# A change to a kernel

A Trainium2 kernel in raw Bass. Each change is traced through the code before it is run; then its result is given, and at the end why.

## The inputs

From the reference program:

~~~python
kernel_name = 'mk_macaron_d1_jaxref_r8_cf6bf5'
_drawn_inputs = setup_inputs
def setup_inputs(seed: int=0):
    np.random.seed(seed)
    _w = jnp.asarray
    def _L0_attn_setup():
        import jax, jax.numpy as jnp
        import numpy as np
        import math
        EMBED_DIM = 256
        NUM_HEADS = 16
        HEAD_DIM = EMBED_DIM // NUM_HEADS
        ROPE_BASE = 10000.0
        def apply_rope(x):
            B, S, H, D = x.shape
            half = D // 2
            positions = jnp.arange(S, dtype=x.dtype)
            inv_freq = 1.0 / ROPE_BASE ** (jnp.arange(0, D, 2, dtype=x.dtype) / D)
            angles = positions[:, None] * inv_freq[None, :]
            sin = jnp.sin(angles)[None, :, None, :]
            cos = jnp.cos(angles)[None, :, None, :]
            x1, x2 = (x[..., :half], x[..., half:])
            return jnp.concatenate([x1 * cos - x2 * sin, x1 * sin + x2 * cos], axis=-1)
        key = jax.random.key(seed)
        ks = jax.random.split(key, 5)
        B, S, E = (2, 256, EMBED_DIM)
        scale = 1.0 / math.sqrt(E)
        return {'x': jax.random.normal(ks[0], (B, S, E), dtype=jnp.float32), 'wq': jax.random.normal(ks[1], (E, E), dtype=jnp.float32) * scale, 'wk': jax.random.normal(ks[2], (E, E), dtype=jnp.float32) * scale, 'wv': jax.random.normal(ks[3], (E, E), dtype=jnp.float32) * scale, 'wo': jax.random.normal(ks[4], (E, E), dtype=jnp.float32) * scale}
    _L0_attn_in = _L0_attn_setup()
    def _L0_ffn_setup():
        import jax, jax.numpy as jnp
        import numpy as np
        D_MODEL = 256
        D_EXPERT = 1024
        EPS = 1e-08
        def ternary_quant(w):
            scale = jnp.mean(jnp.abs(w)) + EPS
            q = jnp.clip(jnp.round(w / scale), -1.0, 1.0) * scale
            return w + jax.lax.stop_gradient(q - w)
        key = jax.random.key(seed)
        k_x, k_up, k_gate, k_down = jax.random.split(key, 4)
        std_in = 1.0 / np.sqrt(D_MODEL)
        std_exp = 1.0 / np.sqrt(D_EXPERT)
        return {'x': jax.random.normal(k_x, (4, 256, D_MODEL), dtype=jnp.float32), 'W_up': jax.random.normal(k_up, (D_EXPERT, D_MODEL), dtype=jnp.float32) * std_in, 'W_gate': jax.random.normal(k_gate, (D_EXPERT, D_MODEL), dtype=jnp.float32) * std_in, 'W_down': jax.random.normal(k_down, (D_MODEL, D_EXPERT), dtype=jnp.float32) * std_exp}
    _L0_ffn_in = _L0_ffn_setup()
    _d = {'L0_attn_x': _L0_attn_in['x'], 'L0_attn_wq': _L0_attn_in['wq'], 'L0_attn_wk': _L0_attn_in['wk'], 'L0_attn_wv': _L0_attn_in['wv'], 'L0_attn_wo': _L0_attn_in['wo'], 'L0_ffn_W_up': _L0_ffn_in['W_up'], 'L0_ffn_W_gate': _L0_ffn_in['W_gate'], 'L0_ffn_W_down': _L0_ffn_in['W_down']}
    _x0 = _d['L0_attn_x']
    _d['L0_attn_x'] = jax.random.normal(jax.random.fold_in(jax.random.key(seed), 1), (16, 256, 256), dtype=_x0.dtype)
    del _x0
    return _d
def setup_inputs(seed=0):
    import zlib
    import numpy as np
    out = dict(_drawn_inputs(seed))
    spreads = {}
    factors = {}
    for name, (base, spread) in spreads.items():
        noise = np.random.default_rng([zlib.crc32(name.encode()), seed]).standard_normal(out[name].shape)
        drawn = base * np.exp(spread * noise) if base else spread * noise
        out[name] = jnp.asarray(drawn.astype(out[name].dtype))
    for name, factor in factors.items():
        out[name] = (out[name] * factor).astype(out[name].dtype)
    return out
~~~

## The kernel

This version passes the check below. Parts that the changes do not touch are left out, as marked.

~~~python
from contextlib import ExitStack
import numpy as np
import concourse.bass as bass
from concourse import mybir
ALU = mybir.AluOpType
ACT = mybir.ActivationFunctionType
AX = mybir.AxisListType
F32 = mybir.dt.float32
F16 = mybir.dt.float16
BF16 = mybir.dt.bfloat16
I32 = mybir.dt.int32
RMAX = bass.bass_isa.ReduceOp.max
RADD = bass.bass_isa.ReduceOp.add
P = 128
NBATCH = 16
SEQ = 256
E = 256
HID = 1024
HEADS = 16
HD = E // HEADS
NT = SEQ // P
NC = E // P
W = NT * E
CHUNKS = HID // P
ROUNDS = CHUNKS // 2
SLOTS = HEADS // 2
STK = 4 * HD
VW = 2 * HD + 1
X_SCALE = 2.0 ** 11
W_SCALE = 2.0 ** 14
Q_SCALE = 2.0 ** 6
QKV_OUT = Q_SCALE / (X_SCALE * W_SCALE)
LN_EPS = 1e-5
QUANT_EPS = 1e-8
MASKED = -1.5 * 2.0 ** 127
MISC = [
# ... lines 37 to 40 left out
STACK_DVE = ("stack_k0", "stack_q0", "stack_q1")
PE_SLOT = ["scores", "product_v", "misc_a", "transpose_0", "up", "gate", "transpose_1", "misc_b",
           "down"]
PE_OTHER = {
# ... lines 45 to 48 left out
ACT_SLOT = ["misc_a", "prob_hi_0", "tanh", "exps_0", "prob_hi_1", "exps_1", "misc_b", "hidden_hi"]
ACT_OTHER = {
# ... lines 51 to 57 left out
ACT_EXTRA = {
    (3, "hidden_hi"): "rope_hi_0", (4, "hidden_hi"): "rope_hi_1",
}
DVE_SLOT = ["row_max", "pv_inverse", "exp_biases", "pv_add", "misc_a", "pv_scale", "silu", "hidden",
            "prob_lo_1", "misc_b"]
DVE_OTHER = {
# ... lines 64 to 68 left out
DVE_EXTRA = {
# ... lines 70 to 76 left out
POOL_SLOT = [
# ... lines 78 to 86 left out
FIRST_STEP = -1
LOOP_FROM, LOOP_TO = 4, 14
LAST_STEP = NBATCH + 3
def live(b):
    return 0 <= b < NBATCH
def misc_before(t, name):
    index = [m[0] for m in MISC].index(name)
    done = sum(live(u - lag) for u in range(FIRST_STEP, t) for _, _, _, lag in MISC)
    return done + sum(live(t - lag) for _, _, _, lag in MISC[:index])
def misc_through(t, name):
    return misc_before(t, name) + 1
def misc_uses(slot, place):
    return [(name, lag) for name, s, p, lag in MISC if (s, p) == (slot, place)]
def rounds_before(t, slot):
    done = sum(ROUNDS * (live(u) + live(u - 3)) for u in range(0, t))
    return done + (min(slot, ROUNDS) * live(t)) + (max(slot - ROUNDS, 0) * live(t - 3))
class Step:
    def __init__(self, first, i=None):
        self.first, self.i = first, i
        self.parity = first % 2
    def live(self, lag):
        return live(self.first - lag)
    def at(self, count, least=1):
        a = count(self.first)
        if self.i is None:
            return max(a, 0)
        slope = count(self.first + 2) - a
        assert count(self.first + 4) - a == 2 * slope and a >= least
        return self.i * slope + a
def run_steps(engine, body, before={}):
    for t in range(FIRST_STEP, LOOP_FROM):
        if t in before:
            before[t]()
        body(Step(t))
    with engine.Fori(0, (LOOP_TO - LOOP_FROM) // 2) as i:
        body(Step(LOOP_FROM, i))
        body(Step(LOOP_FROM + 1, i))
    for t in range(LOOP_TO, LAST_STEP + 1):
        body(Step(t))
def macaron_kernel(nc, x, wqkvo, w_up_t, w_gate_t, w_down_t, ident, mask, rope_cos, rope_sin, out):
    with ExitStack() as ctx:
        def sb(name, shape, dt=F32):
            return ctx.enter_context(nc.sbuf_tensor(name, shape, dt))
        def ps(name, shape, dt=F32):
            return ctx.enter_context(nc.psum_tensor(name, shape, dt))
        def sem(name):
            return ctx.enter_context(nc.semaphore(name))
        ident_f = sb("ident_f", [P, P])
        ident_h = sb("ident_h", [P, P], F16)
        ident_b = sb("ident_b", [P, P], BF16)
        mask_f = sb("mask_f", [P, 2 * P])
        mask_b = sb("mask_b", [P, 2 * P], BF16)
        cos = sb("cos", [P, NT, 2 * E])
        sin = sb("sin", [P, NT, 2 * E])
        raw_up = sb("raw_up", [P, NC * HID])
        raw_gate = sb("raw_gate", [P, NC * HID])
        raw_down = sb("raw_down", [P, CHUNKS * E])
        raw_w = sb("raw_w", [P, NC, 4, E])
        tern_up = sb("tern_up", [P, NC, HID], F16)
        tern_gate = sb("tern_gate", [P, NC, HID], F16)
        tern_down = sb("tern_down", [P, CHUNKS, E], F16)
        below = sb("below", [P, NC * HID], F16)
        w_hi = sb("w_hi", [P, NC, 4, E], F16)
        w_lo = sb("w_lo", [P, NC, 4, E], F16)
        w_absmax = sb("w_absmax", [P, NC * 4])
        w_max = sb("w_max", [P, 4])
        w_max_all = sb("w_max_all", [P, 4])
        w_pow = sb("w_pow", [P, 4])
        w_inv = sb("w_inv", [P, 4])
        w_mul = sb("w_mul", [P, 4])
        abs_sum = sb("abs_sum", [P, 4])
        abs_sum_all = sb("abs_sum_all", [P, 4])
        tern_scale = sb("tern_scale", [P, 4])
        thr_hi = sb("thr_hi", [P, 4])
        thr_lo = sb("thr_lo", [P, 4])
        scale_prod = sb("scale_prod", [P, 4])
        tanh_scale = sb("tanh_scale", [P, 1])
        down_scale = sb("down_scale", [P, 1])
        exp_scale = sb("exp_scale", [P, 1])
        neg_exp_scale = sb("neg_exp_scale", [P, 1])
        proj_scale = sb("proj_scale", [P, 1])
        minus_half = sb("minus_half", [P, NT])
        xs = sb("xs", [P, NBATCH * W])
        stats = {k: sb(f"stats{k}", [P, NT, 6]) for k in (1, 2, 3)}
        mv = {k: sb(f"mv{k}", [P, NT, 2]) for k in (1, 2, 3)}
        var_s = {k: sb(f"var_s{k}", [P, NT]) for k in (1, 2, 3)}
        rstd = {k: sb(f"rstd{k}", [P, NT]) for k in (1, 2, 3)}
        centred = {k: sb(f"centred{k}", [P, NT, E]) for k in (1, 2)}
        xhat = {k: sb(f"xhat{k}", [P, NT, E]) for k in (1, 2, 3)}
        xt_hi = {k: sb(f"xt_hi{k}", [P, NC, SEQ], F16) for k in (1, 2, 3)}
        xt_lo = {k: sb(f"xt_lo{k}", [P, NC, SEQ], F16) for k in (1, 2, 3)}
        tanh_b = sb("tanh_b", [P, 512])
        silu_b = sb("silu_b", [P, 512])
        hid = sb("hid", [P, 2, 512])
        hid_h = sb("hid_h", [P, 2, 2, SEQ], F16)
        hid_l = sb("hid_l", [P, 2, 2, SEQ], F16)
        qk_rows = sb("qk_rows", [P, NT, 2 * E])
        rope_c = sb("rope_c", [P, NT, 2 * E])
        rope_s = sb("rope_s", [P, NT, 2 * E])
        rope_r = sb("rope_r", [P, NT, 2 * E])
        q_row = sb("q_row", [P, NT, HEADS, 4, HD], F16)
        k_row = sb("k_row", [P, NT, HEADS, 4, HD], F16)
        q_stk = sb("q_stk", [P, 2, SLOTS, SEQ], F16)
        k_stk = sb("k_stk", [P, 2, SLOTS, SEQ], F16)
        v_row = sb("v_row", [P, 2, NT * HEADS, VW], F16)
        neg_max = sb("neg_max", [P, 4])
        exp_bias = sb("exp_bias", [P, 4])
        prob = sb("prob", [P, 2, 2, 384])
        prob_t = sb("prob_t", [P, 2, 384])
        prob_h = sb("prob_h", [P, 2, 2, 384], F16)
        prob_l = sb("prob_l", [P, 2, 2, 384], F16)
        inv_sum = sb("inv_sum", [P, NT, 2, 1])
        pv_sum = sb("pv_sum", [P, NT, 2, HD])
        attn = sb("attn", [P, NT, E])
        attn_h = sb("attn_h", [P, NC, SEQ], F16)
        attn_l = sb("attn_l", [P, NC, SEQ], F16)
        up_ps = ps("up_ps", [P, 512])
        gate_ps = ps("gate_ps", [P, 512])
        down_ps = ps("down_ps", [P, 512])
        score_ps = ps("score_ps", [P, 2, 512])
        probt_ps = ps("probt_ps", [P, 512])
        pv_ps = ps("pv_ps", [P, 512])
        misc_ps = ps("misc_ps", [P, 512])
        misc_h16 = misc_ps[:, :].bitcast(F16)
        x_loaded = [sem("x_even_loaded"), sem("x_odd_loaded")]
        up_loaded, gate_loaded, down_loaded = sem("up_loaded"), sem("gate_loaded"), sem("down_loaded")
        w_loaded, ident_loaded, mask_loaded = sem("w_loaded"), sem("ident_loaded"), sem("mask_loaded")
        rope_loaded, out_stored = sem("rope_loaded"), sem("out_stored")
        abs_done, abs_all, tern_done = sem("abs_done"), sem("abs_all"), sem("tern_done")
        wmax_done, wmax_all, split_done = sem("wmax_done"), sem("wmax_all"), sem("split_done")
        casts_done, ones_done = sem("casts_done"), sem("ones_done")
        scales_done, w_scales_done = sem("scales_done"), sem("w_scales_done")
        below_done = sem("below_done")
        misc_written, scores_done, probt_done = sem("misc_written"), sem("scores_done"), sem("probt_done")
        pv_done, up_done, gate_done = sem("pv_done"), sem("up_done"), sem("gate_done")
        down_done = sem("down_done")
        misc_taken = sem("misc_taken")
        stats_done = {k: sem(f"stats_done{k}") for k in (1, 2, 3)}
        mean_done = {k: sem(f"mean_done{k}") for k in (1, 2, 3)}
        var_done = {k: sem(f"var_done{k}") for k in (1, 2, 3)}
        rstd_done = {k: sem(f"rstd_done{k}") for k in (1, 2, 3)}
        centred_done = {k: sem(f"centred_done{k}") for k in (1, 2)}
        xhat_done = {k: sem(f"xhat_done{k}") for k in (1, 2, 3)}
        xt_hi_done = {k: sem(f"xt_hi_done{k}") for k in (1, 2, 3)}
        tanh_done, silu_done, hid_done = sem("tanh_done"), sem("silu_done"), sem("hid_done")
        hid_h_done, hid_l_done = sem("hid_h_done"), sem("hid_l_done")
        rope_mul_done = sem("rope_mul_done")
        rope_done, row_hi_done = sem("rope_done"), sem("row_hi_done")
        row_lo_done = [[sem(f"{m}_lo_done{tile}") for tile in range(NT)] for m in "qk"]
        v_hi_done = sem("v_hi_done")
        max_done, bias_done = sem("max_done"), sem("bias_done")
        exp_done = [sem("exp_done0"), sem("exp_done1")]
        prob_h_done, prob_t_done = sem("prob_h_done"), sem("prob_t_done")
        prob_l_done = [sem("prob_l_done0"), sem("prob_l_done1")]
        inv_done, pv_sum_done, attn_done = sem("inv_done"), sem("pv_sum_done"), sem("attn_done")
        attn_h_done = sem("attn_h_done")
        ffn1_added, ffn2_added = sem("ffn1_added"), sem("ffn2_added")
        def x_rows(st, lag, lo=0, n=W):
            return xs[:, bass.ds(st.at(lambda t: (t - lag) * W + lo, least=0), n)]
        def copy_stack(engine, st, name, lag, copy):
            tile = int(name[-1])
            stk = q_stk if name.startswith("stack_q") else k_stk
            engine.wait_ge(misc_written, st.at(lambda t: misc_through(t, name)))
            copy(stk[:, (st.first - lag) % 2, :, tile * P:(tile + 1) * P],
                 misc_h16[:, :].rearrange("p (s n) -> p s n", n=P)).then_inc(misc_taken, 1)
        def row_lo(engine, st, tile, m):
            if not st.live(1):
                return
            row, places = ((q_row, slice(1, 3)), (k_row, slice(1, 4, 2)))[m]
            r = rope_r[:, tile, :].rearrange("p (m h d) -> p m h d", m=2, d=HD)[:, m]
            engine.wait_ge(row_hi_done, st.at(lambda t: 4 * (t - 1) + 2 * tile + m + 1))
            engine.tensor_tensor(row[:, tile, :, places, :], r[:, :, None, :].to_broadcast([P, HEADS, 2, HD]),
                                 row[:, tile, :, 0:1, :].to_broadcast([P, HEADS, 2, HD]), ALU.subtract
                                 ).then_inc(row_lo_done[m][tile], 1)
        x_dram = x.rearrange("b (n p) e -> b p n e", p=P)
        out_dram = out.rearrange("b (n p) e -> b p n e", p=P)
        block = ctx.enter_context(nc.Block())
        @block.sync
        def _(sp):
            def rows(b):
                return xs[:, bass.ds(b * W, W)].rearrange("p (n e) -> p n e", n=NT)
            sp.dma_start(rows(0), x_dram[0]).then_inc(x_loaded[0], 16)
            sp.dma_start(raw_up[:, :], w_up_t).then_inc(up_loaded, 16)
            sp.dma_start(raw_down[:, :], w_down_t).then_inc(down_loaded, 16)
            sp.dma_start(rows(1), x_dram[1]).then_inc(x_loaded[1], 16)
            sp.dma_start(cos[:, :, :], rope_cos).then_inc(rope_loaded, 16)
            sp.dma_start(sin[:, :, :], rope_sin).then_inc(rope_loaded, 16)
            with sp.Fori(1, NBATCH // 2) as i:
                for b in range(2):
                    sp.wait_ge(x_loaded[b], i * 16)
                    sp.dma_start(xs[:, bass.ds(i * (2 * W) + b * W, W)].rearrange("p (n e) -> p n e", n=NT),
                                 x_dram[bass.ds(i * 2 + b, 1)].rearrange("o p n e -> (o p) n e")
                                 ).then_inc(x_loaded[b], 16)
            with sp.Fori(0, NBATCH) as b:
                sp.wait_ge(ffn2_added, b + 1)
                sp.dma_start(out_dram[bass.ds(b, 1)].rearrange("o p n e -> (o p) n e"),
                             xs[:, bass.ds(b * W, W)].rearrange("p (n e) -> p n e", n=NT)
                             ).then_inc(out_stored, 16)
            sp.wait_ge(out_stored, 16 * NBATCH)
        @block.tensor
        def _(pe):
            def split_product(dst, pairs, flags):
                for n, (lhs, rhs) in enumerate(pairs):
                    mm = pe.matmul(dst, lhs, rhs, start=flags and n == 0, stop=n == len(pairs) - 1,
                                   skip_group_check=True)
                return mm
            def three(a_hi, a_lo, b_hi, b_lo):
                return [(a_hi, b_hi), (a_hi, b_lo), (a_lo, b_hi)]
            def scores(st, s):
                pe.wait_ge(misc_taken, st.at(lambda t: misc_through(t - 1, "stack_k1")))
                par = st.parity
                for j in range(2):
                    pe.wait_ge(exp_done[j], st.at(lambda t: SLOTS * (t - 2) + s))
                    pe.matmul(score_ps[:, j, P:3 * P], ident_b[:, :], mask_b[:, :], start=True, stop=False,
                              skip_group_check=True)
                    q = q_stk[STK * j:STK * (j + 1), par, s, :]
                    k = k_stk[STK * j:STK * (j + 1), par, s, :]
                    pe.matmul(score_ps[:, j, 0:2 * P], q[:, P:2 * P], k[:, 0:2 * P], start=False, stop=True,
                              skip_group_check=True)
                    mm = pe.matmul(score_ps[:, j, 2 * P:3 * P], q[:, 0:P], k[:, 0:P], start=False, stop=True,
                                   skip_group_check=True)
                mm.then_inc(scores_done, 1)
            def pair_of(s, back):
                return (2, s - back) if s >= back else (3, s - back + SLOTS)
            def product_v(st, s):
                lag, pair = pair_of(s, 2)
                if not st.live(lag):
                    return
                for j in range(2):
                    pe.wait_ge(prob_l_done[j], st.at(lambda t: SLOTS * (t - lag) + pair + 1))
                pe.wait_ge(pv_sum_done, st.at(lambda t: SLOTS * (t - lag) + pair))
                v = v_row[:, (st.first - lag) % 2, :, :].rearrange("p (n h) w -> p n h w", n=NT)
                first = True
                for j in range(2):
                    h = 2 * pair + j
                    for tile, blocks in ((0, [(0, 0)]), (1, [(1, 0), (2, 1)])):
                        dst = pv_ps[:, (2 * tile + j) * VW:(2 * tile + j + 1) * VW]
                        for col, keys in blocks:
                            for part in (prob_h, prob_l):
                                mm = pe.matmul(dst, part[:, pair % 2, j, col * P:(col + 1) * P], v[:, keys, h, :],
                                               start=first, stop=True, skip_group_check=True)
                                first = False
                mm.then_inc(pv_done, 1)
            def transpose_probs(st, s, j):
                lag, pair = pair_of(s, 1)
                if not st.live(lag):
                    return
                pe.wait_ge(exp_done[j], st.at(lambda t: SLOTS * (t - lag) + pair + 1))
                if j == 0:
                    pe.wait_ge(prob_l_done[1], st.at(lambda t: SLOTS * (t - lag) + pair))
                else:
                    pe.wait_ge(prob_t_done, st.at(lambda t: SLOTS * (t - lag) + pair + 1))
                for n, col in enumerate((2, 0, 1)):
                    mm = pe.transpose(probt_ps[:, n * P:(n + 1) * P], prob[:, pair % 2, j, col * P:(col + 1) * P],
                                      ident_f[:, :])
                mm.then_inc(probt_done, 1)
            def up_gate(st, s, dst, tern, done, read):
                k, lag, r = (1, 0, s) if s < ROUNDS else (3, 3, s - ROUNDS)
                if not st.live(lag):
                    return
                if st.first == 0 and s == 0:
                    pe.wait_ge(tern_done, 1 if dst is up_ps else 2)
                pe.wait_ge(misc_taken, st.at(
                    lambda t: misc_through(t - 1, "norm1") if k == 1 else misc_through(t, "norm3")))
                pe.wait_ge(read, st.at(lambda t: rounds_before(t, s)))
                for m in range(2):
                    at = (2 * r + m) * P
                    pairs = [(tern[:, c, at:at + P], part[:, c, :]) for c in range(NC)
                             for part in (xt_hi[k], xt_lo[k])]
                    mm = split_product(dst[:, m * SEQ:(m + 1) * SEQ], pairs, m == 0)
                mm.then_inc(done, 1)
            def down(st, s):
                lag, r = [(4, 3), (0, 0), (0, 1), (0, 2), (0, 3), (3, 0), (3, 1), (3, 2)][s]
                if not st.live(lag):
                    return
                if st.first == 0 and s == 1:
                    pe.wait_ge(tern_done, 3)
                pe.wait_ge(hid_l_done, st.at(lambda t: rounds_before(t, s)))
                if r == 0:
                    if lag == 0:
                        pe.wait_ge(ffn2_added, st.at(lambda t: t - 3))
                    else:
                        pe.wait_ge(ffn1_added, st.at(lambda t: min(t + 1, NBATCH)))
                par = r % 2
                for tile in range(NT):
                    pairs = [(part[:, par, m, tile * P:(tile + 1) * P], tern_down[:, 2 * r + m, :])
                             for m in range(2) for part in (hid_h, hid_l)]
                    mm = split_product(down_ps[:, tile * E:(tile + 1) * E], pairs, r == 0 and tile == 0)
                mm.then_inc(down_done, 1)
            def transpose_rows(src):
                for c in range(NC):
                    for tile in range(NT):
                        mm = pe.transpose(misc_ps[:, c * SEQ + tile * P:c * SEQ + (tile + 1) * P],
                                          src[:, tile, c * P:(c + 1) * P], ident_f[:, :])
                return mm
            def misc(st, s, place):
                for name, lag in misc_uses(s, place):
                    if not st.live(lag):
                        continue
                    pe.wait_ge(misc_taken, st.at(lambda t: misc_before(t, name)))
                    if name.startswith("norm"):
                        k = int(name[-1])
                        pe.wait_ge(xhat_done[k], st.at(lambda t: t - lag + 1))
                        mm = transpose_rows(xhat[k])
                    elif name in ("qk0", "qk1"):
                        tile = int(name[-1])
                        pe.wait_ge(split_done, 8)
                        rows = slice(tile * P, (tile + 1) * P)
                        pairs = [p for c in range(NC) for p in three(
                            xt_hi[2][:, c, rows], xt_lo[2][:, c, rows],
# ... lines 397 to 399 left out
                    elif name == "v":
                        for tile in range(NT):
                            rows = slice(tile * P, (tile + 1) * P)
                            pairs = [p for c in range(NC) for p in three(
                                xt_hi[2][:, c, rows], xt_lo[2][:, c, rows], w_hi[:, c, 2, :], w_lo[:, c, 2, :])]
# ... lines 405 to 408 left out
                    elif name == "out_proj":
                        for tile in range(NT):
                            rows = slice(tile * P, (tile + 1) * P)
                            pairs = [p for c in range(NC) for p in three(
                                attn_h[:, c, rows], attn_l[:, c, rows], w_hi[:, c, 3, :], w_lo[:, c, 3, :])]
                            mm = split_product(misc_ps[:, tile * E:(tile + 1) * E], pairs, tile == 0)
                    else:
                        tile = int(name[-1])
                        row = q_row if name.startswith("stack_q") else k_row
                        pe.wait_ge(row_lo_done[int(row is k_row)][tile], st.at(lambda t: t - lag + 1))
                        for pair in range(SLOTS):
                            mm = pe.transpose(misc_h16[:, pair * P:(pair + 1) * P],
                                              row[:, tile, 2 * pair:2 * pair + 2, :, :].rearrange("p h s d -> p (h s d)"),
                                              ident_h[:, :])
# ... lines 423 to 443 left out
        def _(act):
            def set_up_loads():
                act.dma_start(ident_f[:, :], ident).then_inc(ident_loaded, 16)
                act.dma_start(raw_gate[:, :], w_gate_t).then_inc(gate_loaded, 16)
                act.dma_start(mask_f[:, :], mask).then_inc(mask_loaded, 16)
                act.dma_start(raw_w[:, :, :, :], wqkvo).then_inc(w_loaded, 16)
            def sum_weights():
                for n, (raw, junk, loaded) in enumerate((
                        (raw_up, tern_up, up_loaded), (raw_gate, tern_gate, gate_loaded))):
                    act.wait_ge(loaded, 16)
                    act.activation(junk[:, :, :].rearrange("p a b -> p (a b)"), raw[:, :], ACT.Abs,
                                   accum_out=abs_sum[:, n:n + 1]).then_inc(abs_done, 1)
            def split_misc(st, name, lag, dst, done):
                act.wait_ge(misc_written, st.at(lambda t: misc_through(t, name)))
                act.activation(dst[:, :, :].rearrange("p c n -> p (c n)"), misc_ps[:, :], ACT.Copy).then_inc(done, 1)
            def misc(st, s, place):
                for name, lag in misc_uses(s, place):
# ... lines 461 to 467 left out
                    elif name in ("qk0", "qk1"):
                        act.wait_ge(misc_written, st.at(lambda t: misc_through(t, name)))
                        act.activation(qk_rows[:, int(name[-1]), :], misc_ps[:, :], ACT.Copy).then_inc(misc_taken, 1)
                    elif name == "v":
                        act.wait_ge(ones_done, 1)
                        act.wait_ge(misc_written, st.at(lambda t: misc_through(t, name)))
                        act.activation(v_row[:, (st.first - lag) % 2, :, 0:HD],
                                       misc_ps[:, :].rearrange("p (m d) -> p m d", d=HD), ACT.Copy,
                                       scale=QKV_OUT).then_inc(v_hi_done, 1)
                    elif name.startswith("stack") and name not in STACK_DVE:
                        copy_stack(act, st, name, lag, lambda dst, src: act.activation(dst, src, ACT.Copy))
            def rope_hi(st, tile):
                if not st.live(1):
                    return
                act.wait_ge(rope_done, st.at(lambda t: 2 * (t - 1) + tile + 1))
                r = rope_r[:, tile, :].rearrange("p (m h d) -> p m h d", m=2, d=HD)
                for m, (row, places) in enumerate(((q_row, slice(0, 4, 3)), (k_row, slice(0, 4, 2)))):
                    dst = row[:, tile, :, places, :]
                    src = r[:, m, :, None, :].to_broadcast([P, HEADS, 2, HD])
                    act.activation(dst, src, ACT.Copy).then_inc(row_hi_done, 1)
            def prob_hi(st, s, j):
                lag, pair = (2, s - 1) if s else (3, SLOTS - 1)
                if not st.live(lag):
                    return
                act.wait_ge(probt_done, st.at(lambda t: 2 * (SLOTS * (t - lag) + pair) + j + 1))
                act.activation(prob_h[:, pair % 2, j, :], probt_ps[:, 0:384], ACT.Copy).then_inc(prob_h_done, 1)
                if j == 0:
                    act.wait_ge(prob_l_done[0], st.at(lambda t: SLOTS * (t - lag) + pair - 1))
                    act.activation(prob_t[:, pair % 2, :], probt_ps[:, 0:384], ACT.Copy).then_inc(prob_t_done, 1)
            def exps(st, s, j):
                act.wait_ge(bias_done, st.at(lambda t: SLOTS * (t - 2) + s + 1))
                act.activation(prob[:, s % 2, j, 0:256], score_ps[:, j, 0:256], ACT.Exp,
                               bias=exp_bias[:, j:j + 1], scale=exp_scale[:, :])
                act.activation(prob[:, s % 2, j, 256:384], score_ps[:, j, 256:384], ACT.Exp,
                               bias=exp_bias[:, 2 + j:3 + j], scale=exp_scale[:, :]).then_inc(exp_done[j], 1)
            def tanh(st, s):
                if not st.live(0 if s < ROUNDS else 3):
                    return
                act.wait_ge(up_done, st.at(lambda t: rounds_before(t, s) + 1))
                act.activation(tanh_b[:, :], up_ps[:, :], ACT.Tanh, scale=tanh_scale[:, :]).then_inc(tanh_done, 1)
            def hidden_hi(st, s):
                if not st.live(0 if s < ROUNDS else 3):
                    return
                act.wait_ge(hid_done, st.at(lambda t: rounds_before(t, s) + 1))
                act.activation(hid_h[:, s % 2, :, :].rearrange("p m n -> p (m n)"), hid[:, s % 2, :],
                               ACT.Copy).then_inc(hid_h_done, 1)
# ... lines 514 to 532 left out
        def _(dve):
            def set_up_constants():
                dve.memset(minus_half[:, :], -0.5).then_inc(casts_done, 1)
                dve.memset(v_row[:, :, :, 2 * HD:VW], 1.0).then_inc(ones_done, 1)
            def set_up_casts():
                dve.wait_ge(ident_loaded, 16)
                dve.tensor_copy(ident_h[:, :], ident_f[:, :]).then_inc(casts_done, 1)
                dve.wait_ge(mask_loaded, 16)
                dve.tensor_copy(mask_b[:, :], mask_f[:, :]).then_inc(casts_done, 1)
                dve.tensor_copy(ident_b[:, :], ident_f[:, :]).then_inc(casts_done, 1)
            def set_up_ternary():
                def scales(m):
                    dve.tensor_scalar(tern_scale[:, m], abs_sum_all[:, m], 1.0 / (E * HID), QUANT_EPS,
                                      ALU.mult, ALU.add).then_inc(scales_done, 1)
                def thresholds(m):
                    dve.tensor_scalar(thr_hi[:, m], tern_scale[:, m], 0.5, None, ALU.mult).then_inc(scales_done, 1)
                    dve.tensor_scalar(thr_lo[:, m], tern_scale[:, m], -0.5, None, ALU.mult).then_inc(scales_done, 1)
                def ternary(n, raw, tern):
                    if n:
                        dve.wait_ge(tern_done, n)
                    dve.tensor_scalar(below[:, :], raw[:, :], thr_lo[:, n:n + 1], None, ALU.is_lt
                                      ).then_inc(below_done, 1)
                    dve.wait_ge(below_done, n + 1)
                    dve.scalar_tensor_tensor(out=tern[:, :, :].rearrange("p a b -> p (a b)"), in0=raw[:, :],
                                             scalar=thr_hi[:, n:n + 1], in1=below[:, :], op0=ALU.is_gt,
                                             op1=ALU.subtract).then_inc(tern_done, 1)
                dve.wait_ge(abs_all, 1)
                scales(slice(0, 2))
                dve.wait_ge(scales_done, 1)
                thresholds(slice(0, 2))
                dve.tensor_scalar(tanh_scale[:, :], tern_scale[:, 0:1], 0.5 / X_SCALE, None, ALU.mult
                                  ).then_inc(scales_done, 1)
# ... lines 565 to 572 left out
                dve.wait_ge(abs_all, 2)
                scales(slice(2, 3))
                dve.wait_ge(scales_done, 6)
                thresholds(slice(2, 3))
                dve.tensor_tensor(down_scale[:, :], scale_prod[:, 0:1], tern_scale[:, 2:3], ALU.mult
                                  ).then_inc(scales_done, 1)
                dve.wait_ge(scales_done, 9)
                ternary(2, raw_down, tern_down)
            def weight_maxima():
                dve.wait_ge(w_loaded, 16)
                dve.tensor_reduce(w_absmax[:, :], raw_w[:, :, :, :].rearrange("p c m e -> p (c m) e"), AX.X, ALU.max,
                                  apply_absolute_value=True).then_inc(w_scales_done, 1)
                dve.wait_ge(w_scales_done, 1)
                dve.tensor_tensor(w_max[:, :], w_absmax[:, 0:4], w_absmax[:, 4:8], ALU.max).then_inc(wmax_done, 1)
# ... lines 587 to 605 left out
            def split_weights_hi():
                for m in range(4):
                    dve.tensor_scalar(w_hi[:, :, m, :], raw_w[:, :, m, :], w_mul[:, m:m + 1], None, ALU.mult
                                      ).then_inc(split_done, 1)
            def split_weights_lo():
                for m in range(4):
                    dve.wait_ge(split_done, m + 1)
                    dve.scalar_tensor_tensor(out=w_lo[:, :, m, :], in0=raw_w[:, :, m, :], scalar=w_mul[:, m:m + 1],
                                             in1=w_hi[:, :, m, :], op0=ALU.mult, op1=ALU.subtract
                                             ).then_inc(split_done, 1)
            def wait_norm_rows(st, k, lag):
                if not st.live(lag):
                    return
                if k == 1:
                    dve.wait_ge(x_loaded[(st.first - lag) % 2], st.at(lambda t: 16 * ((t - lag) // 2) + 16))
                elif k == 2:
                    dve.wait_ge(ffn1_added, st.at(lambda t: t - lag + 1))
                else:
                    dve.wait_ge(misc_taken, st.at(lambda t: misc_through(t, "out_proj")))
            def norm_stats(st, k, lag):
                if st.live(lag):
                    for tile in range(NT):
                        dve.bn_stats(stats[k][:, tile, :], x_rows(st, lag, tile * E, E)).then_inc(stats_done[k], 1)
            def wait_stats(st, k, lag):
                if st.live(lag):
                    dve.wait_ge(stats_done[k], st.at(lambda t: 2 * (t - lag + 1)))
            def norm_mean(st, k, lag):
                if st.live(lag):
                    for tile in range(NT):
                        dve.bn_aggr(mv[k][:, tile, :], stats[k][:, tile, :]).then_inc(mean_done[k], 1)
            def norm_var(st, k, lag):
                if st.live(lag):
                    dve.wait_ge(mean_done[k], st.at(lambda t: 2 * (t - lag + 1)))
                    dve.tensor_scalar(var_s[k][:, :, None], mv[k][:, :, 1:2], X_SCALE ** -2, LN_EPS * X_SCALE ** -2,
                                      ALU.mult, ALU.add).then_inc(var_done[k], 1)
            def norm_apply(st, k, lag):
                if not st.live(lag):
                    return
                dve.wait_ge(rstd_done[k], st.at(lambda t: t - lag + 1))
                for tile in range(NT):
                    a = dve.tensor_scalar(xhat[k][:, tile, :], x_rows(st, lag, tile * E, E), mv[k][:, tile, 0:1],
                                          rstd[k][:, tile:tile + 1], ALU.subtract, ALU.mult)
                a.then_inc(xhat_done[k], 1)
            def add_residual(st, src, scale, lag, done):
                rows = x_rows(st, lag)
                return dve.scalar_tensor_tensor(out=rows, in0=src[:, :], scalar=scale[:, :], in1=x_rows(st, lag),
                                                op0=ALU.mult, op1=ALU.add).then_inc(done, 1)
            def ffn_added(st, s):
                lag, done = {1: (4, ffn2_added), 5: (0, ffn1_added)}[s]
                if not st.live(lag):
                    return
                dve.wait_ge(down_done, st.at(lambda t: rounds_before(t, s - 1)))
                add_residual(st, down_ps, down_scale, lag, done)
            def low_part(st, lag, dst, high, hi_done):
                dve.wait_ge(hi_done, st.at(lambda t: t - lag + 1))
                dve.tensor_tensor(dst[:, :, :].rearrange("p c n -> p (c n)"), misc_ps[:, :],
                                  high[:, :, :].rearrange("p c n -> p (c n)"), ALU.subtract).then_inc(misc_taken, 1)
            def misc(st, s, place):
                for name, lag in misc_uses(s, place):
# ... lines 665 to 673 left out
                    elif name == "v":
                        v = v_row[:, (st.first - lag) % 2, :, :]
                        dve.wait_ge(v_hi_done, st.at(lambda t: t - lag + 1))
                        dve.scalar_tensor_tensor(out=v[:, :, HD:2 * HD],
                                                 in0=misc_ps[:, :].rearrange("p (m d) -> p m d", d=HD),
                                                 scalar=QKV_OUT, in1=v[:, :, 0:HD], op0=ALU.mult,
                                                 op1=ALU.subtract).then_inc(misc_taken, 1)
                    elif name == "out_proj":
                        dve.wait_ge(misc_written, st.at(lambda t: misc_through(t, name)))
                        add_residual(st, misc_ps, proj_scale, lag, misc_taken)
            def row_max(st, s):
                dve.wait_ge(scores_done, st.at(lambda t: SLOTS * (t - 2) + s + 1))
                dve.tensor_reduce(neg_max[:, 0:2], score_ps[:, :, 0:256], AX.X, ALU.max, negate=True)
                dve.tensor_reduce(neg_max[:, 2:4], score_ps[:, :, 256:384], AX.X, ALU.max, negate=True
                                  ).then_inc(max_done, 1)
            def exp_biases(st, s):
                dve.wait_ge(max_done, st.at(lambda t: SLOTS * (t - 2) + s + 1))
                dve.tensor_scalar(exp_bias[:, :], neg_max[:, :], exp_scale[:, :], None, ALU.mult
                                  ).then_inc(bias_done, 1)
            def pv_parts(s):
                return (2, s - 2) if s >= 2 else (3, s - 2 + SLOTS)
            pv = pv_ps[:, 0:4 * VW].rearrange("p (n j w) -> p n j w", n=NT, j=2)
            def pv_inverse(st, s):
                lag, pair = pv_parts(s)
                if st.live(lag):
                    dve.wait_ge(pv_done, st.at(lambda t: SLOTS * (t - lag) + pair + 1))
                    dve.reciprocal(inv_sum[:, :, :, :], pv[:, :, :, 2 * HD:VW]).then_inc(inv_done, 1)
            def pv_add(st, s):
                lag, pair = pv_parts(s)
                if st.live(lag):
                    dve.wait_ge(pv_done, st.at(lambda t: SLOTS * (t - lag) + pair + 1))
                    dve.tensor_reduce(pv_sum[:, :, :, :].rearrange("p n j d -> p (n j) d"),
                                      pv_ps[:, 0:4 * VW].rearrange("p (m w) -> p m w", w=VW)[:, :, 0:2 * HD]
                                      .rearrange("p m (a d) -> p m d a", a=2), AX.X, ALU.add
                                      ).then_inc(pv_sum_done, 1)
            def pv_scale(st, s):
                lag, pair = pv_parts(s)
                if st.live(lag):
                    if pair == 0:
                        dve.wait_ge(attn_h_done, st.at(lambda t: t - lag))
                    dve.wait_ge(inv_done, st.at(lambda t: SLOTS * (t - lag) + pair + 1))
                    dve.wait_ge(pv_sum_done, st.at(lambda t: SLOTS * (t - lag) + pair + 1))
                    dve.tensor_tensor(attn[:, :, 2 * pair * HD:2 * (pair + 1) * HD]
                                      .rearrange("p n (j d) -> p n j d", j=2), pv_sum[:, :, :, :],
                                      inv_sum[:, :, :, :].to_broadcast([P, NT, 2, HD]), ALU.mult
                                      ).then_inc(attn_done, 1)
            def prob_lo_1(st, s):
                lag, pair = (2, s - 1) if s else (3, SLOTS - 1)
                if not st.live(lag):
                    return
                dve.wait_ge(prob_h_done, st.at(lambda t: 2 * (SLOTS * (t - lag) + pair + 1)))
                dve.tensor_tensor(prob_l[:, pair % 2, 1, :], probt_ps[:, 0:384], prob_h[:, pair % 2, 1, :],
                                  ALU.subtract).then_inc(prob_l_done[1], 1)
            def silu(st, s):
                if not st.live(0 if s < ROUNDS else 3):
                    return
                dve.wait_ge(tanh_done, st.at(lambda t: rounds_before(t, s) + 1))
                dve.scalar_tensor_tensor(out=silu_b[:, :], in0=tanh_b[:, :], scalar=1.0, in1=up_ps[:, :],
                                         op0=ALU.add, op1=ALU.mult).then_inc(silu_done, 1)
            def hidden(st, s):
                if not st.live(0 if s < ROUNDS else 3):
                    return
                dve.wait_ge(hid_l_done, st.at(lambda t: rounds_before(t, s) - 1))
                dve.wait_ge(gate_done, st.at(lambda t: rounds_before(t, s) + 1))
                dve.wait_ge(silu_done, st.at(lambda t: rounds_before(t, s) + 1))
                dve.scalar_tensor_tensor(out=hid[:, s % 2, :], in0=silu_b[:, :], scalar=0.25 / X_SCALE ** 2,
                                         in1=gate_ps[:, :], op0=ALU.mult, op1=ALU.mult).then_inc(hid_done, 1)
# ... lines 741 to 744 left out
            def step(st):
                for s in range(SLOTS):
                    for what in DVE_OTHER.get(s, DVE_SLOT):
                        for extra in DVE_EXTRA.get((s, what), []):
                            if extra == "ffn_added":
                                ffn_added(st, s)
                            elif extra.startswith("lo"):
                                row_lo(dve, st, int(extra[-2]), int(extra[-1]))
                            else:
                                k = int(extra[-1])
                                norm_parts[extra[:-2]](st, k, lag_of_norm[k])
                        if what in parts:
                            parts[what](st, s)
                        elif what.startswith("misc"):
                            misc(st, s, what[-1])
                        elif what.startswith("prob_lo_1"):
                            prob_lo_1(st, s)
                        elif what == "row_max" and st.live(2):
                            row_max(st, s)
                        elif what == "exp_biases" and st.live(2):
                            exp_biases(st, s)
                    if st.first == 0 and s < ROUNDS:
                        (weight_maxima, weight_powers, split_weights_hi, split_weights_lo)[s]()
            set_up_constants()
            run_steps(dve, step, before={0: set_up_ternary, 1: set_up_casts})
        @block.gpsimd
        def _(pool):
            def rstd_power(st, k, lag):
                if not st.live(lag):
                    return
                pool.wait_ge(var_done[k], st.at(lambda t: t - lag + 1))
                pool.tensor_tensor(rstd[k][:, :], var_s[k][:, :], minus_half[:, :], ALU.pow).then_inc(rstd_done[k], 1)
            def norm_apply(st, k, lag):
                if not st.live(lag):
                    return
                rows = x_rows(st, lag).rearrange("p (n e) -> p n e", n=NT)
                pool.tensor_tensor(centred[k][:, :, :], rows, mv[k][:, :, 0:1].to_broadcast([P, NT, E]), ALU.subtract
                                   ).then_inc(centred_done[k], 1)
                pool.wait_ge(centred_done[k], st.at(lambda t: t - lag + 1))
                pool.wait_ge(rstd_done[k], st.at(lambda t: t - lag + 1))
                pool.tensor_tensor(xhat[k][:, :, :], centred[k][:, :, :], rstd[k][:, :, None].to_broadcast([P, NT, E]),
                                   ALU.mult).then_inc(xhat_done[k], 1)
            def rope_mul(st, tile):
                if not st.live(1):
                    return
                if st.first == 1 and tile == 0:
                    pool.wait_ge(rope_loaded, 32)
                pool.wait_ge(misc_taken, st.at(lambda t: misc_through(t, f"qk{tile}")))
                pool.tensor_tensor(rope_c[:, tile, :], qk_rows[:, tile, :], cos[:, tile, :], ALU.mult)
                pool.tensor_tensor(rope_s[:, tile, :], qk_rows[:, tile, :], sin[:, tile, :], ALU.mult
                                   ).then_inc(rope_mul_done, 1)
            def rope_add(st, tile):
                if not st.live(1):
                    return
                pool.wait_ge(rope_mul_done, st.at(lambda t: 2 * (t - 1) + tile + 1))
                def halves(a):
                    return a[:, tile, :].rearrange("p (h a d) -> p h a d", a=2, d=HD // 2)
                pool.tensor_tensor(halves(rope_r), halves(rope_c), halves(rope_s)[:, :, ::-1, :], ALU.add
                                   ).then_inc(rope_done, 1)
            def prob_lo_0(st, s):
                lag, pair = (2, s - 1) if s else (3, SLOTS - 1)
                if not st.live(lag):
                    return
                pool.wait_ge(prob_t_done, st.at(lambda t: SLOTS * (t - lag) + pair + 1))
                pool.tensor_tensor(prob_l[:, pair % 2, 0, :], prob_t[:, pair % 2, :], prob_h[:, pair % 2, 0, :],
                                   ALU.subtract).then_inc(prob_l_done[0], 1)
            def hidden_lo(st, s):
                if not st.live(0 if s < ROUNDS else 3):
                    return
                pool.wait_ge(hid_h_done, st.at(lambda t: rounds_before(t, s) + 1))
                pool.tensor_tensor(hid_l[:, s % 2, :, :].rearrange("p m n -> p (m n)"), hid[:, s % 2, :],
                                   hid_h[:, s % 2, :, :].rearrange("p m n -> p (m n)"), ALU.subtract
                                   ).then_inc(hid_l_done, 1)
            def step(st):
                lag_of_norm = {1: -1, 2: 0, 3: 3}
                for s in range(SLOTS):
                    if st.first == 0 and s == 1:
                        max_all()
                    for what in POOL_SLOT[s]:
                        if what == "hidden_lo":
                            hidden_lo(st, s)
                        elif what == "prob_lo":
                            prob_lo_0(st, s)
                        elif what.startswith("mul"):
                            rope_mul(st, int(what[-1]))
                        elif what.startswith("add"):
                            rope_add(st, int(what[-1]))
                        elif what.startswith("lo"):
                            row_lo(pool, st, int(what[-2]), int(what[-1]))
                        elif what.startswith("pow"):
                            rstd_power(st, int(what[-1]), lag_of_norm[int(what[-1])])
                        elif what.startswith("apply"):
                            norm_apply(st, int(what[-1]), lag_of_norm[int(what[-1])])
            def sum_all():
                pool.wait_ge(abs_done, 2)
                pool.partition_all_reduce(abs_sum_all[:, 0:2], abs_sum[:, 0:2], P, RADD).then_inc(abs_all, 1)
                pool.wait_ge(abs_done, 3)
                pool.partition_all_reduce(abs_sum_all[:, 2:3], abs_sum[:, 2:3], P, RADD).then_inc(abs_all, 1)
            def max_all():
                pool.wait_ge(wmax_done, 1)
                pool.partition_all_reduce(w_max_all[:, :], w_max[:, :], P, RMAX).then_inc(wmax_all, 1)
            pool.wait_ge(casts_done, 1)
            run_steps(pool, step, before={0: sum_all})
def kernel(L0_attn_x, L0_attn_wq, L0_attn_wk, L0_attn_wv, L0_attn_wo, L0_ffn_W_up, L0_ffn_W_gate, L0_ffn_W_down):
    import concourse.bacc as bacc
    from concourse.bass_utils import run_bass_kernel_spmd
    def rows_to_partitions(a):
        a = np.ascontiguousarray(a)
        return np.ascontiguousarray(a.reshape(a.shape[0] // P, P, a.shape[1]).transpose(1, 0, 2).reshape(P, -1))
    wqkvo = np.stack([rows_to_partitions(w).reshape(P, NC, E)
                      for w in (L0_attn_wq, L0_attn_wk, L0_attn_wv, L0_attn_wo)], axis=2)
    freq = (1.0 / np.float32(10000.0) ** (np.arange(0, HD, 2, dtype=np.float32) / np.float32(HD))).astype(np.float32)
    angle = np.arange(SEQ, dtype=np.float32)[:, None] * freq[None, :]
    s, c = np.sin(angle) * np.float32(QKV_OUT), np.cos(angle) * np.float32(QKV_OUT)
    def table(first_half, second_half):
        head = np.concatenate([first_half, second_half], axis=1).astype(np.float32)
        return np.ascontiguousarray(np.tile(head, (1, 2 * HEADS)).reshape(NT, P, 2 * E).transpose(1, 0, 2))
    future = np.triu(np.full((P, P), MASKED, dtype=np.float32), k=1)
    arrays = {
        "x": np.ascontiguousarray(L0_attn_x),
        "wqkvo": np.ascontiguousarray(wqkvo),
        "w_up_t": rows_to_partitions(np.asarray(L0_ffn_W_up).T),
        "w_gate_t": rows_to_partitions(np.asarray(L0_ffn_W_gate).T),
        "w_down_t": rows_to_partitions(np.asarray(L0_ffn_W_down).T),
        "ident": np.eye(P, dtype=np.float32),
        "mask": np.concatenate([future, future], axis=1),
        "rope_cos": table(c, c),
        "rope_sin": table(s, -s),
    }
    nc = bacc.Bacc("TRN2", target_bir_lowering=False, num_devices=1)
    args = [nc.dram_tensor(n, a.shape, mybir.dt.from_np(a.dtype), kind="ExternalInput").ap() for n, a in arrays.items()]
    out = nc.dram_tensor("out", (NBATCH, SEQ, E), F32, kind="ExternalOutput").ap()
    macaron_kernel(nc, *args, out)
    return run_bass_kernel_spmd(nc, [arrays], core_ids=[0]).results[0]["out"]
~~~

## The check

Each version is built for the chip and then run in the instruction-level simulator with its race detector on. The run must end, and the outputs must be finite and agree with the reference within bounds. A version can fail by a data race, a semaphore race, a deadlock, NaN or inf, wrong values, a read of memory that it has not written, or a refusal by the build. The simulator fills memory that was never written with NaN and refuses most reads of bytes that still belong to an earlier tile. The race detector takes semaphore waits and drains, with what follows from them, as order. Queue order serves between TensorE's matmuls and transposes, except in the row-tile case below; on another engine it does not order a compute instruction's write after an earlier compute instruction's read, whatever the distance. It also counts as data races, when nothing orders them, two engines on one PSUM bank and 32-partition quadrant, reads included; two matmuls from different row tiles of one tiling mode into one bank and quadrant; and two Pool instructions in which different Q7 cores both read or both write the same 16 partitions, the cores being counted from each operand's start partition. A wait on an engine's compute instruction covers its earlier compute instructions. Most reads of SBUF or PSUM bytes last written under another tensor's name are refused, padding included.

## Change 1, to the kernel above

~~~diff
--- before.py
+++ after.py
@@ -187,7 +187,7 @@
         q_row = sb("q_row", [P, NT, HEADS, 4, HD], F16)
         k_row = sb("k_row", [P, NT, HEADS, 4, HD], F16)
         q_stk = sb("q_stk", [P, 2, SLOTS, SEQ], F16)
-        k_stk = sb("k_stk", [P, 2, SLOTS, SEQ], F16)
+        k_pad = sb("k_pad", [P, 2, SLOTS, 2, SEQ], F16)
         v_row = sb("v_row", [P, 2, NT * HEADS, VW], F16)
         neg_max = sb("neg_max", [P, 4])
         exp_bias = sb("exp_bias", [P, 4])
@@ -215,6 +215,7 @@
         abs_done, abs_all, tern_done = sem("abs_done"), sem("abs_all"), sem("tern_done")
         wmax_done, wmax_all, split_done = sem("wmax_done"), sem("wmax_all"), sem("split_done")
         casts_done, ones_done = sem("casts_done"), sem("ones_done")
+        pad_zeroed = sem("pad_zeroed")
         scales_done, w_scales_done = sem("scales_done"), sem("w_scales_done")
         below_done = sem("below_done")
         misc_written, scores_done, probt_done = sem("misc_written"), sem("scores_done"), sem("probt_done")
@@ -245,10 +246,19 @@
             return xs[:, bass.ds(st.at(lambda t: (t - lag) * W + lo, least=0), n)]
         def copy_stack(engine, st, name, lag, copy):
             tile = int(name[-1])
-            stk = q_stk if name.startswith("stack_q") else k_stk
+            par = (st.first - lag) % 2
+            cols = slice(tile * P, (tile + 1) * P)
+            src = misc_h16[:, :].rearrange("p (s n) -> p s n", n=P)
             engine.wait_ge(misc_written, st.at(lambda t: misc_through(t, name)))
-            copy(stk[:, (st.first - lag) % 2, :, tile * P:(tile + 1) * P],
-                 misc_h16[:, :].rearrange("p (s n) -> p s n", n=P)).then_inc(misc_taken, 1)
+            if name.startswith("stack_q"):
+                copy(q_stk[:, par, :, cols], src).then_inc(misc_taken, 1)
+                return
+            if st.first == lag:
+                engine.wait_ge(pad_zeroed, 2)
+            for j in range(2):
+                half = slice(STK * j, STK * (j + 1))
+                c = copy(k_pad[half, par, :, j, cols], src[half])
+            c.then_inc(misc_taken, 1)
         def row_lo(engine, st, tile, m):
             if not st.live(1):
                 return
@@ -299,8 +309,8 @@
                     pe.wait_ge(exp_done[j], st.at(lambda t: SLOTS * (t - 2) + s))
                     pe.matmul(score_ps[:, j, P:3 * P], ident_b[:, :], mask_b[:, :], start=True, stop=False,
                               skip_group_check=True)
-                    q = q_stk[STK * j:STK * (j + 1), par, s, :]
-                    k = k_stk[STK * j:STK * (j + 1), par, s, :]
+                    q = q_stk[:, par, s, :]
+                    k = k_pad[:, par, s, j, :]
                     pe.matmul(score_ps[:, j, 0:2 * P], q[:, P:2 * P], k[:, 0:2 * P], start=False, stop=True,
                               skip_group_check=True)
                     mm = pe.matmul(score_ps[:, j, 2 * P:3 * P], q[:, 0:P], k[:, 0:P], start=False, stop=True,
@@ -843,6 +853,8 @@
             def max_all():
                 pool.wait_ge(wmax_done, 1)
                 pool.partition_all_reduce(w_max_all[:, :], w_max[:, :], P, RMAX).then_inc(wmax_all, 1)
+            pool.memset(k_pad[STK:2 * STK, :, :, 0, :], 0.0).then_inc(pad_zeroed, 1)
+            pool.memset(k_pad[0:STK, :, :, 1, :], 0.0).then_inc(pad_zeroed, 1)
             pool.wait_ge(casts_done, 1)
             run_steps(pool, step, before={0: sum_all})
 def kernel(L0_attn_x, L0_attn_wq, L0_attn_wk, L0_attn_wv, L0_attn_wo, L0_ffn_W_up, L0_ffn_W_gate, L0_ffn_W_down):
~~~

### Trace

1. The diff, hunk by hunk.
- Hunk 1: `k_stk` [128, 2, 8, 256] F16 becomes `k_pad` [128, 2, 8, 2, 256] F16 in SBUF.
- Hunk 2: new semaphore `pad_zeroed`.
- Hunk 3: `copy_stack` keeps one copy for q; for k it makes two copies of 64 partitions each from `misc_ps` into `k_pad[half, par, :, j, cols]`, with a wait on `pad_zeroed` when `st.first == lag` and one `misc_taken` increment.
- Hunk 4: the two score matmuls read all 128 partitions of `q_stk` and `k_pad[:, par, s, j, :]`, into `score_ps[:, j]`.
- Hunk 5: two Pool memsets of `k_pad` halves, each incrementing `pad_zeroed`.

2. SBUF space. `k_stk` was 2·8·256·2 = 8192 bytes per partition; `k_pad` is 16384. Does it still fit? Sum in KiB per partition:
- ident_f 0.5, ident_h 0.25, ident_b 0.25, mask_f 1, mask_b 0.5, cos 4, sin 4: 10.5.
- raw_up, raw_gate, raw_down, raw_w 8 each: 32. Three tern 4 each: 12. below 4, w_hi 4, w_lo 4: 12. Running 66.5.
- xs 16·512·4 bytes = 32. Running 98.5.
- centred 2·2, xhat 3·2, xt_hi 3·1, xt_lo 3·1: 16. Running 114.5.
- tanh_b 2, silu_b 2, hid 4, hid_h 2, hid_l 2: 12. qk_rows and three rope tensors 4 each: 16. Running 142.5.
- q_row 4, k_row 4, q_stk 8, k_pad 16, v_row 2·32·33·2 = 4224 bytes, about 4.1: running 178.6.
- prob 6, prob_t 3, prob_h 3, prob_l 3, pv_sum 0.25, attn 2, attn_h 1, attn_l 1: 19.25. Running 197.9.
- About thirty small scale and statistics tensors add roughly 1.
The total is near 199 KiB. The Trainium skill, "SBUF — State Buffer", gives about 208 KiB usable on trn2, so some 9 KiB remain.

3. Layout and values. `STK` = 64. The PE transposes `row[:, tile, 2 * pair:2 * pair + 2, :, :]` as "p (h s d)", so in `misc_h16` block `pair`, partitions 0–63 hold head 2·pair and 64–127 hold head 2·pair+1. For j = 0 the copy writes `k_pad[0:64, par, :, 0, cols]`, and the memset zeroes `k_pad[64:128, :, :, 0, :]`. For j = 1 the copy writes `k_pad[64:128, par, :, 1, cols]`, and the memset zeroes `k_pad[0:64, :, :, 1, :]`. With tile 0 and 1 covering columns 0–127 and 128–255, and both parities zeroed, every byte read has a writer under the name `k_pad`. For s = 3, j = 1: the sum over partitions 0–63 is q of head 6 times zero, over 64–127 q of head 7 times k of head 7. Could the zero product give NaN? Only if the other head's q were inf or NaN, and those same values feed that head's own score in slot j = 0. `q_stk[:, par, :, cols]` is written on all 128 partitions. The scores equal the old ones.

4. Operand legality. Copy source `src[half]` is [64, 8, 128] F16 read from PSUM, starting at partition 0 or 64; the destination starts at the same partition, shape [64, 8, 128], s step 512 elements. `stack_k0` is in `STACK_DVE`, `stack_k1` is not and goes to ACT through the printed `elif`. Both engines may read PSUM at any dtype; each copy has one input. The memsets act on SBUF, 64 partitions from 0 or 64, free pattern [2, 8, 256] with steps 4096, 512, 1, all below the 16-bit step limit. The matmuls have K = 128, M = 128, N = 256 or 128, each inside one bank of `score_ps`. Accumulation flags are unchanged: the mask matmul with `start=True` clears bank j and writes columns 128–383; the next overwrites 0–127 and adds on 128–255; the last adds on 256–383. All three now use the full 128 rows, so no row tiles remain.

5. The two memsets on Pool. The Trainium skill, "GPSIMD Engine Reference", warns that consecutive Pool instructions are no barrier between Q7 cores. The check counts cores from each operand's start partition. Memset one: cores 0–3 write partitions 64–127. Memset two: cores 0–3 write partitions 0–63. No 16-partition group is shared, and the bytes are disjoint.
The following Pool instructions, for example `rstd_power` at step −1 after `pool.wait_ge(casts_done, 1)`, write `rstd[1]` from partition 0, so core 4 writes partitions 64–79, which core 0 writes in memset one. `casts_done` comes from DVE's first memset and says nothing of Pool's memsets; `var_done` comes from DVE's norm chain at step −1, before DVE waits on `pad_zeroed`. No printed wait orders memset one before that write. Is this a conflict by partition alone, across different tensors? The check's wording is "different Q7 cores both read or both write the same 16 partitions", with no mention of the same bytes or tensor. It lists this beside the PSUM bank rule, which also needs no shared address. Read as worded, the pair qualifies: memset one's core 0 writes partitions 64–79, and the first Pool write from partition 0 has core 4 write the same partitions.

6. Which instruction comes first. `POOL_SLOT` is left out, so its order is not quoted. `lag_of_norm` gives norm 1 lag −1, so at step −1 only `pow1` and `apply1` are live. `rstd_power` waits on `var_done[1]` ≥ 1; `norm_apply` issues its first `tensor_tensor` into `centred[1]` with no wait. Either writes 128 partitions from 0. If neither sat on Pool at step −1, `sum_all` follows, waiting on `abs_done` only. No line on Pool waits on `pad_zeroed`. Memset two is harmless there: cores 0–3 on partitions 0–63 match the later mapping. Every other printed Pool operand starts at partition 0; memset one is the first that does not.

7. `pad_zeroed`. Two increments of 1, waited at 2 only: a single set of increments meets it. The wait is emitted at `st.first == lag`, batch 0. `scores` at t = 2 needs `misc_through(t - 1, "stack_k1")`, so `stack_k1` falls at step 1, outside the loop that starts at 4. The PE waits on `misc_taken` through `stack_k1`, whose increment follows ACT's `engine.wait_ge(pad_zeroed, 2)`; zeros precede the first read, and later trips including batch 15 inherit that order. The memsets have no wait ahead, so no cycle arises.

8. `misc_taken`. One increment per k use, on the j = 1 copy; the check lets a wait on it cover the j = 0 copy. Counts stay as before. Reuse of parity `par` follows earlier score reads: the transposes behind `misc_written` come after those matmuls in the PE queue, and the Trainium skill, "PSUM — Partial Sum Buffer", states that matmuls complete in program order.

9. Weighing. Space, values, legality, semaphore counts and the PE's read of the zeros all close. The open point is steps 5 and 6: the memset starting at partition 64 against the next Pool write starting at 0, different cores on the same 16 partitions with no wait between. It does not depend on schedule and is met at step −1, before any other new code runs. The doubt is whether the rule needs the same tensor. The forecast is a data race.

Verdict before the run: it fails with a data race (chance of passing: 35 in 100).

### Result

The version failed with a data race.

~~~text
RaceCondition: Serialization hazard (Pool instruction with Q7 core 0 writing SBUF partitions 64-79 then Pool instruction with Q7 core 4 writing SBUF partitions 64-79): the earlier instruction is Pool instruction #5 and engine Pool is only synchronized with Pool instructions through #4 when the current instruction issues; two Q7 cores both reading, or both writing, the same 16 SBUF partitions at the same time can corrupt data and hang the Pool engine (seen on trn2 hardware). Make the Pool engine wait for the earlier instruction's completion before it issues the current one.
Earlier instruction:
I-8493 :  PL Memset out=[dt.float16@k_pad_set+524288:[[8192, 64], [512, 16], [1, 256]]] mode=Const constant=0  update:S[pad_zeroed]++1
Current instruction:
I-8497 :  PL TensorTensor wait:S[var_done1]>=1 out=[dt.float32@rstd1_set:[[2, 128], [1, 2]]] in=[dt.float32@var_s1_set:[[2, 128], [1, 2]], dt.float32@minus_half_set:[[2, 128], [1, 2]]] op=AluOpType.pow  update:S[rstd_done1]++1
~~~

## Trying a fix

Steps 5 and 6 found this fault: memset one is Pool #5 (core 0, partitions 64-79), and the `rstd1` write is the current instruction (core 4). Pool is synchronized only through #4, so it has to wait for `pad_zeroed` before `run_steps`, which covers every later Pool instruction.

~~~diff
--- before.py
+++ after.py
@@ -856,4 +856,5 @@
             pool.memset(k_pad[STK:2 * STK, :, :, 0, :], 0.0).then_inc(pad_zeroed, 1)
             pool.memset(k_pad[0:STK, :, :, 1, :], 0.0).then_inc(pad_zeroed, 1)
+            pool.wait_ge(pad_zeroed, 2)
             pool.wait_ge(casts_done, 1)
             run_steps(pool, step, before={0: sum_all})
~~~

The count of 2 is reached only when both memsets have completed, so every later Pool instruction follows them. The memsets have no wait ahead of them, so no cycle arises, and the increments and the space are unchanged. Between the memsets, cores 0-3 touch disjoint partitions. The remaining risk is a second fault that the early stop hid, in the half copies or the 128-row score matmuls; the trace found none there. Chance of passing: 90 in 100.

The patched version passed the check.

The run confirms that one Pool wait orders the memset at partition 64 before the later Pool instructions; it was not made on a chip. The patch cures the fault and keeps all of the change. It gives up the overlap of the memsets with Pool's next work. The count 2 also covers memset two, whose cores 0-3 on partitions 0-63 match the later numbering. No other printed Pool operand starts above partition 0, so no other place needs mending.

## Why change 1 failed

The rule comes from the check and the message: two Pool instructions in which different Q7 cores both read, or both write, the same 16 partitions need an order between them, from a semaphore wait or a drain, even where the tensors differ. Here both write. Before the change, every printed Pool operand starts at partition 0, so each group of 16 partitions keeps one core and no such wait was needed. The message reports corruption and hangs seen on trn2.

The trace in hindsight. Step 5 decided it, by counting the cores from each operand's start partition. Step 6 rested on the left-out `POOL_SLOT`; the message settles that the `pow` write is the later instruction of the reported pair. Step 7 inferred step 1 for `stack_k1` from the wait in `scores`, since `MISC` is left out. The result settles the doubt of step 9: the rule does not need the same tensor. The patched version keeps `k_pad`, the half copies and the full-row matmuls, which supports steps 2, 3, 4 and 8 in the simulator.

To carry over. When a change adds a Pool instruction or moves the start partition of a Pool operand, number the Q7 cores from each operand's start partition and compare them with the other Pool instructions, whatever tensors these touch. Where different cores both read, or both write, the same 16 partitions, look for a wait or drain that makes Pool issue the later instruction only after the earlier one has completed, be it directly or through another engine.
